# A change to a kernel

A Trainium2 kernel in Tile for eight cores. Each change is traced through the code before it is run; then its result is given, and at the end why.

## The inputs

From the reference program:

~~~python
kernel_name = 'mk_xattn_ffn_d1_seqx_r4_b780c4'
~~~

The reference program's inputs, by name, type and shape, before any split over the cores:

~~~text
x: bfloat16 [1, 2048, 256]
ctx_1024: bfloat16 [1, 1601, 256]
L0_xattn_Wq: bfloat16 [256, 256]
L0_xattn_bq: bfloat16 [256]
L0_xattn_Wk: bfloat16 [256, 256]
L0_xattn_bk: bfloat16 [256]
L0_xattn_Wv: bfloat16 [256, 256]
L0_xattn_bv: bfloat16 [256]
L0_xattn_Wo: bfloat16 [256, 256]
L0_xattn_bo: bfloat16 [256]
L0_ffn_w1: bfloat16 [1024, 256]
L0_ffn_b1: bfloat16 [1024]
L0_ffn_w2: bfloat16 [256, 1024]
L0_ffn_b2: bfloat16 [256]
~~~

## The kernel

This version passes the check below.

~~~python
import concourse.bass as bass
from concourse import mybir
from concourse.kernels.custom_comms.operand import get_peer_info
from concourse.libnrt import PhysicalAddress, logical_to_physical_core_id
from concourse.masks import make_identity
A = mybir.ActivationFunctionType
O = mybir.AluOpType
X = mybir.AxisListType.X
f32 = mybir.dt.float32
bf = mybir.dt.bfloat16
i32 = mybir.dt.int32
f16 = mybir.dt.float16
PSUM = bass.MemoryType.PSUM
S = 1601
NB = 13
NCH = 32
LAST = S - 12 * 128
MAGIC = 1536.0
BIG = 2.0**80
EPS = 1e-5
KQ = 1e-5 / 127
FLOOR1 = 1e-5 * EPS
FLOOR2 = 1e-5 * EPS**0.5
GROUPS = [list(range(8))]
def input_shard_spec():
    ax = ("core_a", "core_b", "hbm")
    return {
        "x": (None, ax, None),
        "L0_ffn_w1": (ax, None),
        "L0_ffn_w2": (None, ax),
    }
def kernel(tc, ins, outs):
    nc = tc.nc
    x, ctx = ins["x"], ins["ctx_1024"]
    wq, wk, wv, wo = (ins["L0_xattn_W" + c] for c in "qkvo")
    bq, bv, bo = (ins["L0_xattn_b" + c] for c in "qvo")
    w1, b1, w2, b2 = (ins["L0_ffn_" + n] for n in ("w1", "b1", "w2", "b2"))
    out = outs[0]
    with tc.sbuf_pool(name="sb", bufs=1) as p:
        def T(shape, dt, name):
            return p.tile(shape, dt, name=name)
        xs = T([128, 2, 256], bf, "xs")
        nc.sync.dma_start(out=xs[:], in_=x[0].rearrange("(p t) d -> p t d", t=2))
        brow = T([1, 3, 256], bf, "brow")
        wq_s = T([128, 2, 256], bf, "wq_s")
        wk_s = T([128, 2, 256], bf, "wk_s")
        nc.sync.dma_start(out=wq_s[:], in_=wq[:, :].rearrange("(k p) d -> p k d", p=128))
        nc.sync.dma_start(out=wk_s[:], in_=wk[:, :].rearrange("(k p) d -> p k d", p=128))
        cx = T([128, NB, 256], bf, "cx")
        for c in range(3):
            nc.sync.dma_start(
                out=cx[:, 4 * c : 4 * c + 4, :],
                in_=ctx[0, 512 * c : 512 * c + 512, :].rearrange("(j p) d -> p j d", p=128),
            )
            if c == 0:
                nc.sync.dma_start(out=brow[:, 0, :], in_=bq[None, :])
        nc.sync.dma_start(out=cx[:LAST, 12, :], in_=ctx[0, 1536:S, :])
        w1s = T([128, 256], bf, "w1s")
        w2s = T([128, 2, 128], bf, "w2s")
        nc.sync.dma_start(out=w1s[:], in_=w1[:, :])
        nc.sync.dma_start(out=w2s[:], in_=w2[:, :].rearrange("(k p) f -> p k f", p=128))
        wo_s = T([128, 2, 256], bf, "wo_s")
        wv_s = T([128, 2, 256], bf, "wv_s")
        nc.sync.dma_start(out=wo_s[:], in_=wo[:, :].rearrange("(k p) d -> p k d", p=128))
        nc.sync.dma_start(out=wv_s[:], in_=wv[:, :].rearrange("(k p) d -> p k d", p=128))
        nc.sync.dma_start(out=brow[:, 1, :], in_=bv[None, :])
        nc.sync.dma_start(out=brow[:, 2, :], in_=bo[None, :])
        b1r = T([128, 1024], bf, "b1r")
        nc.sync.dma_start(out=b1r[:], in_=b1[None, :].to_broadcast([128, 1024]))
        b2b = T([128, 256], bf, "b2b")
        G = nc.gpsimd
        idb = T([128, 128], bf, "idb")
        make_identity(nc, idb[:])
        warm = T([128, 512], bf, "warm")
        nc.vector.memset(warm[:], 0.0)
        tiny = T([128, 1], f32, "tiny")
        nc.scalar.activation(out=tiny[:], in_=warm[:, 0:1], func=A.Exp)
        mhalf = T([128, 2], f32, "mhalf")
        nc.vector.memset(mhalf[:], -0.5)
        magic = T([128, 1], f32, "magic")
        nc.vector.memset(magic[:], MAGIC)
        phalf = T([128, 1], f32, "phalf")
        nc.vector.memset(phalf[:], 0.5)
        mone = T([128, 1], f32, "mone")
        nc.vector.memset(mone[:], -1.0)
        nmagic = T([128, 1], f32, "nmagic")
        nc.vector.memset(nmagic[:], -MAGIC)
        onesb = T([128, 128], bf, "onesb")
        nc.vector.memset(onesb[:], 1.0)
        onesf = T([128, 128], f32, "onesf")
        nc.vector.memset(onesf[:], 1.0)
        idh = T([128, 128], f16, "idh")
        nbig = T([128, 128], bf, "nbig")
        ctxT = [T([128, 2, 512 if c < 3 else LAST], bf, f"ctxT{c}") for c in range(4)]
        xnT = [T([128, 2, 128], bf, f"xnT{t}") for t in range(2)]
        wqk = T([128, 2, 256], bf, "wqk")
        qb = T([128, 2], f32, "qb")
        qT = [T([128, 2, 128], bf, f"qT{t}") for t in range(2)]
        part = T([128, 2], f32, "part")
        junk = T([128, 256], f32, "junk")
        tot = T([128, 2], f32, "tot")
        totg = T([128, 8, 2], f32, "totg")
        wraw = T([128, 512], bf, "wraw")
        bcol = T([128, 4], bf, "bcol")
        woT = T([128, 2, 256], bf, "woT")
        wvo = T([128, 2, 256], bf, "wvo")
        bsum = T([128, 256], f32, "bsum")
        slot = T([128, 512], bf, "slot")
        every = T([128, 8, 512], bf, "every")
        xn = [T([128, 256], bf, f"xn{t}") for t in range(2)]
        rs = [T([128, 1], f32, f"rs{t}") for t in range(2)]
        mv = [T([128, 2], f32, f"mv{t}") for t in range(2)]
        P = [[T([128, 512 if c < 3 else LAST], bf, f"P{t}{c}") for c in range(4)] for t in range(2)]
        E = [T([128, 512 if c < 3 else LAST], f32, f"E{c}") for c in range(4)]
        MK = [T([128, 512 if c < 3 else LAST], bf, f"MK{c}") for c in range(4)]
        M8 = [T([128, 32], f32, f"M8{t}") for t in range(2)]
        NM = [T([128, 1], f32, f"NM{t}") for t in range(2)]
        FL = T([128, NCH], bf, "FL")
        FI = T([1, 4], i32, "FI")
        FX = T([128, 2], bf, "FX")
        cand = [T([128, NCH, 8], f32, f"cand{t}") for t in range(2)]
        cand2 = T([128, NCH * 8], f32, "cand2")
        rsum = [T([128, 4], f32, f"rsum{t}") for t in range(2)]
        res = [T([128, 7, 256], bf, f"res{t}") for t in range(2)]
        wk1 = T([128, S], f32, "wk1")
        wk2 = T([128, S], f32, "wk2")
        wkp = T([128, S], bf, "wkp")
        cnt = T([128, 1], f32, "cnt")
        pp_cm = tc.psum_pool(name="ps", bufs=1)
        pp = pp_cm.__enter__()
        def B(tag, shape, dt):
            return pp.tile(shape, dt, name="p" + tag, tag=tag, bufs=1)
        ENG = {mybir.EngineType.PE, mybir.EngineType.Activation, mybir.EngineType.DVE, mybir.EngineType.Pool}
        with tc.manual_schedule(engines=ENG):
            pwarm = B("x", [128, 512], f32)
            def dummy(n):
                for i in range(n):
                    nc.tensor.matmul(pwarm[:], warm[:, 0:128], warm[:], start=True, stop=True)
            def lnstat(t):
                st = T([128, 6], f32, f"st{t}")
                nc.vector.bn_stats(out=st[:], in_=xs[:, t, :])
                nc.vector.bn_aggr(out=mv[t][:], in_=st[:])
                nc.vector.tensor_scalar(out=rs[t][:], in0=mv[t][:, 1:2], scalar1=EPS, scalar2=None, op0=O.add)
                G.tensor_tensor(out=rs[t][:], in0=rs[t][:], in1=mhalf[:, 0:1], op=O.pow)
            pcs = {}
            def ctx_t(c, half=None):
                if half is None:
                    pc = B(("a2", "x", "b1", "x")[c], [128, 2, 512], bf)
                    js, off = range(4 if c < 3 else 1), 0
                else:
                    pc = B(("a2", "a1")[half], [128, 2, 256], bf)
                    js, off = range(2 * half, 2 * half + 2), 256 * half
                for j in js:
                    rows = 128 if c < 3 else LAST
                    for k in range(2):
                        nc.tensor.transpose(
                            pc[:, k, j * 128 - off : j * 128 - off + rows],
                            cx[:rows, 4 * c + j, k * 128 : (k + 1) * 128],
                            idb[:rows, :rows],
                        )
                pcs[c, half] = pc
            def ctx_e(c, eng, half=None):
                w = 512 if c < 3 else LAST
                pc = pcs[c, half]
                d = slice(0, w) if half is None else slice(256 * half, 256 * half + 256)
                src = pc[:, :, :w] if half is None else pc[:]
                if eng == "v":
                    nc.vector.tensor_copy(out=ctxT[c][:, :, d], in_=src)
                else:
                    nc.scalar.activation(out=ctxT[c][:, :, d], in_=src, func=A.Copy)
            def xn_(t):
                nc.vector.tensor_scalar(
                    out=xn[t][:], in0=xs[:, t, :], scalar1=mv[t][:, 0:1], scalar2=rs[t][:],
                    op0=O.subtract, op1=O.mult,
                )
            pxt, pqs = {}, {}
            def xn_t(t):
                pxt[t] = B("b2", [128, 2, 128], bf)
                for k in range(2):
                    nc.tensor.transpose(pxt[t][:, k, :], xn[t][:, k * 128 : (k + 1) * 128], idb[:])
            def proj(t):
                for j in range(2):
                    pq = pqs[t, j] = B(("b0", "r" if t == 0 else "x")[j], [128, 128], f32)
                    for k in range(2):
                        nc.tensor.matmul(
                            pq[:], wqk[:, k, j * 128 : (j + 1) * 128], xnT[t][:, k, :], start=k == 0, stop=k == 1
                        )
            def qt(t, engs):
                for j in range(2):
                    if engs[j] == "v":
                        nc.vector.tensor_scalar(
                            out=qT[t][:, j, :], in0=pqs[t, j][:], scalar1=1.0 / 16, scalar2=qb[:, j : j + 1],
                            op0=O.mult, op1=O.add,
                        )
                    else:
                        nc.scalar.activation(
                            out=qT[t][:, j, :], in_=pqs[t, j][:], func=A.Identity, scale=1.0 / 16,
                            bias=qb[:, j : j + 1],
                        )
            SC = [[None] * 4, [None] * 4]
            def score(t, c):
                w = 512 if c < 3 else LAST
                if c < 3:
                    tl = B("ab"[t] + str(c), [128, 512], f32)
                    SC[t][c] = tl[:, :]
                else:
                    SC[t][c] = R[:, 65 * t : 65 * t + 65]
                parts = [slice(0, 256), slice(256, 512)] if (t, c) == (0, 0) else [slice(0, w)]
                for i, d in enumerate(parts):
                    for k in range(2):
                        nc.tensor.matmul(
                            SC[t][c][:, d], qT[t][:, k, :], ctxT[c][:, k, d], start=k == 0 and i == 0, stop=k == 1,
                            skip_group_check=True,
                        )
            def scan_steps(t, c):
                n = 10 if c < 3 else 2
                w = 512 if c < 3 else LAST
                for i in range(n):
                    lo, hi = w * i // n, w * (i + 1) // n
                    nc.vector.max(out=cand[t][:, 10 * c + i, :], in_=SC[t][c][:, lo:hi])
                    yield
            def scan(t, c):
                for _ in scan_steps(t, c):
                    pass
            def top32(t):
                m8 = M8[t]
                src = cand[t][:].rearrange("p a b -> p (a b)")
                nc.vector.max(out=m8[:, 0:8], in_=src)
                yield
                for r in range(3):
                    nc.vector.match_replace(
                        out=cand2[:], in_to_replace=m8[:, 8 * r : 8 * r + 8], in_values=src, imm_value=-3.0e38
                    )
                    yield
                    src = cand2[:]
                    nc.vector.max(out=m8[:, 8 * r + 8 : 8 * r + 16], in_=src)
                    if r < 2:
                        yield
            def hidden(t):
                nc.vector.tensor_scalar(
                    out=FL[:], in0=cand[t][:, :, 7], scalar1=M8[t][:, 31:32], scalar2=None, op0=O.is_gt, op1=O.add,
                    accum_out=FX[:, t : t + 1],
                )
            dummy(4)
            dummy(2)
            lnstat(0)
            lnstat(1)
            G.tensor_scalar(out=nbig[:], in0=idb[:], scalar1=-BIG, scalar2=None, op0=O.mult)
            G.dma_start(out=b2b[:], in_=b2[None, :].to_broadcast([128, 256]))
            pw = B("r", [128, 2, 256], f32)
            for i in range(2):
                for o in range(2):
                    nc.tensor.matmul(
                        pw[:, i, :], wq_s[:, o, i * 128 : (i + 1) * 128], wk_s[:, o, :], start=o == 0, stop=o == 1
                    )
            nc.scalar.activation(out=wqk[:], in_=pw[:], func=A.Copy)
            xn_(0)
            pm = B("b1", [128, 512], f32)
            for i in range(2):
                nc.tensor.matmul(
                    pm[:, i : i + 1], brow[:, 0, i * 128 : (i + 1) * 128], onesb[0:1, 0:1], start=True, stop=True
                )
            nc.vector.tensor_copy(out=bcol[:, 0:2], in_=pm[:, 0:2])
            xn_t(0)
            nc.vector.tensor_copy(out=xnT[0][:], in_=pxt[0][:])
            for j in range(2):
                for o in range(2):
                    nc.tensor.matmul(
                        pm[:, 4 + j : 5 + j], wk_s[:, o, j * 128 : (j + 1) * 128], bcol[:, o : o + 1],
                        start=o == 0, stop=o == 1,
                    )
            nc.vector.tensor_scalar(out=qb[:], in0=pm[:, 4:6], scalar1=1.0 / 16, scalar2=None, op0=O.mult)
            ctx_t(0, 0)
            ctx_e(0, "v", 0)
            proj(0)
            ctx_t(0, 1)
            qt(0, "sv")
            ctx_e(0, "v", 1)
            xn_(1)
            ctx_t(1)
            ctx_e(1, "s")
            score(0, 0)
            ctx_t(2)
            xn_t(1)
            ctx_e(2, "s")
            scan(0, 0)
            score(0, 1)
            ctx_t(3)
            score(0, 2)
            nc.scalar.activation(out=xnT[1][:], in_=pxt[1][:], func=A.Copy)
            ctx_e(3, "s")
            proj(1)
            qt(1, "ss")
            R = B("r", [128, 512], f32)
            score(1, 3)
            score(0, 3)
            pt = B("x", [128, 512], bf)
            for k in range(2):
                nc.tensor.transpose(pt[:, k * 128 : k * 128 + 128], w1s[:, k * 128 : (k + 1) * 128], idb[:])
                nc.tensor.transpose(pt[:, 256 + k * 128 : 384 + k * 128], w2s[:, k, :], idb[:])
            nc.scalar.activation(out=junk[:], in_=w1s[:], func=A.Abs, accum_out=part[:, 0:1])
            nc.scalar.activation(out=junk[:], in_=w2s[:], func=A.Abs, accum_out=part[:, 1:2])
            nc.scalar.activation(out=wraw[:], in_=pt[:], func=A.Copy)
            scan(0, 1)
            scan(0, 2)
            scan(0, 3)
            scan_b = [scan_steps(1, c) for c in range(4)]
            next(scan_b[3])
            g_0 = top32(0)
            next(g_0)
            score(1, 0)
            pm = B("b2", [128, 512], f32)
            nc.tensor.matmul(pm[:, 0:2], onesf[:], part[:], start=True, stop=True)
            for i in range(2):
                nc.tensor.matmul(
                    pm[:, 2 + i : 3 + i], brow[:, 1, i * 128 : (i + 1) * 128], onesb[0:1, 0:1], start=True, stop=True
                )
            nc.scalar.activation(out=tot[:], in_=pm[:, 0:2], func=A.Copy)
            nc.scalar.activation(out=bcol[:, 2:4], in_=pm[:, 2:4], func=A.Copy)
            pt = B("x", [128, 2, 256], bf)
            for k in range(2):
                for c in range(2):
                    nc.tensor.transpose(
                        pt[:, k, c * 128 : c * 128 + 128], wo_s[:, c, k * 128 : (k + 1) * 128], idb[:]
                    )
            nc.scalar.activation(out=woT[:], in_=pt[:], func=A.Copy)
            nc.scalar.activation(out=NM[0][:], in_=M8[0][:, 0:1], func=A.Copy, scale=-1.0)
            score(1, 1)
            score(1, 2)
            pv = B("x", [128, 2, 256], f32)
            for k in range(2):
                for o in range(2):
                    nc.tensor.matmul(
                        pv[:, k, :], wv_s[:, o, k * 128 : (k + 1) * 128], woT[:, o, :], start=o == 0, stop=o == 1
                    )
            nc.scalar.activation(out=wvo[:], in_=pv[:], func=A.Copy)
            pb_ = R[:, 256:512]
            for o in range(2):
                nc.tensor.matmul(
                    pb_, bcol[:, 2 + o : 3 + o].to_broadcast([128, 128]), woT[:, o, :], start=False, stop=False,
                    skip_group_check=True,
                )
            nc.tensor.matmul(pb_, onesb[0:1, :], brow[:, 2, :], start=False, stop=True, skip_group_check=True)
            nc.scalar.activation(out=bsum[:], in_=pb_, func=A.Copy)
            def maskexp(t, cs):
                for c in cs:
                    nc.scalar.activation(out=MK[c][:], in_=SC[t][c], func=A.Relu, scale=-1.0, bias=M8[t][:, 31:32])
                    nc.tensor.matmul(SC[t][c], nbig[:], MK[c][:], start=False, stop=True, skip_group_check=True)
            def expsum(t, c):
                nc.scalar.activation(
                    out=P[t][c][:], in_=SC[t][c], func=A.Exp, bias=NM[t][:], accum_out=rsum[t][:, c : c + 1]
                )
            def keep_warm(n, bank="x"):
                pd = B(bank, [128, 512], f32)
                for i in range(n):
                    nc.tensor.matmul(pd[:], warm[:, 0:128], warm[:], start=True, stop=True)
            def one_scan():
                for g_ in scan_b:
                    try:
                        next(g_)
                        return True
                    except StopIteration:
                        pass
                return False
            def run(*gs):
                gs = list(gs)
                while gs:
                    for g_ in list(gs):
                        try:
                            next(g_)
                        except StopIteration:
                            gs.remove(g_)
            one_scan()
            for _ in g_0:
                one_scan()
            maskexp(0, range(4))
            while one_scan():
                pass
            Z = [[T([128, 1], f32, f"z{t}_{i}") for i in range(32)] for t in range(2)]
            def fill():
                hidden(0)
                yield
                nc.vector.tensor_copy(out=idh[:], in_=idb[:])
                yield
                nc.vector.tensor_reduce(out=Z[0][26][:], in_=rsum[0][:], axis=X, op=O.add)
                yield
                nc.vector.reciprocal(out=Z[0][27][:], in_=Z[0][26][:])
            def expe(c):
                nc.scalar.activation(out=E[c][:], in_=SC[1][c], func=A.Exp, bias=NM[1][:])
            g_t = top32(1)
            next(g_t)
            for c in range(4):
                expsum(0, c)
            nc.scalar.activation(out=NM[1][:], in_=M8[1][:, 0:1], func=A.Copy, scale=-1.0)
            run(g_t, fill())
            keep_warm(2)
            with tc.collective(replica_groups=GROUPS, shared_outs=[totg[:]], sems=1) as cc:
                inc = cc.remote_dma_broadcast_einops(totg[:], tot[:], remote_sem=cc.sems[0], repeat="R p f -> S p R f")
                cc.wait_inc(cc.sems[0], inc, acquire=[totg[:]])
            ws = T([128, 2], f32, "ws")
            ws4 = T([128, 4, 2], f32, "ws4")
            G.tensor_tensor(out=ws4[:], in0=totg[:, 0:4, :], in1=totg[:, 4:8, :], op=O.add)
            G.tensor_tensor(out=ws4[:, 0:2, :], in0=ws4[:, 0:2, :], in1=ws4[:, 2:4, :], op=O.add)
            G.tensor_tensor(out=ws[:], in0=ws4[:, 0, :], in1=ws4[:, 1, :], op=O.add)
            G.tensor_scalar(out=ws[:], in0=ws[:], scalar1=1.0 / 262144, scalar2=1e-5, op0=O.mult, op1=O.max)
            wsk = T([128, 1], f32, "wsk")
            G.tensor_scalar(out=wsk[:], in0=ws[:, 0:1], scalar1=KQ, scalar2=None, op0=O.mult)
            winv = T([128, 1], f32, "winv")
            idw = T([128, 128], f32, "idw")
            G.tensor_tensor(out=winv[:], in0=wsk[:], in1=mone[:], op=O.pow)
            hi = T([128, 2], f32, "hi")
            lo = T([128, 2], f32, "lo")
            G.tensor_scalar(out=hi[:], in0=ws[:], scalar1=0.5, scalar2=None, op0=O.mult)
            G.tensor_scalar(out=lo[:], in0=ws[:], scalar1=-0.5, scalar2=None, op0=O.mult)
            tn = T([128, 512], bf, "tn")
            xb = T([128, 2, 256], f32, "xb")
            for i in range(2):
                d = slice(256 * i, 256 * i + 256)
                G.tensor_scalar(out=slot[:, d], in0=wraw[:, d], scalar1=hi[:, i : i + 1], scalar2=None, op0=O.is_gt)
                G.tensor_scalar(out=tn[:, d], in0=wraw[:, d], scalar1=lo[:, i : i + 1], scalar2=None, op0=O.is_lt)
            G.tensor_tensor(out=slot[:, 0:512], in0=slot[:, 0:512], in1=tn[:], op=O.subtract)
            with tc.collective(replica_groups=GROUPS, shared_outs=[every[:]], sems=1) as cc:
                inc = cc.remote_dma_broadcast_einops(every[:], slot[:], remote_sem=cc.sems[0], repeat="R p f -> S p R f")
                G.tensor_scalar(out=idw[:], in0=idb[:], scalar1=winv[:], scalar2=None, op0=O.mult)
                for t in range(2):
                    G.tensor_tensor(out=xb[:, t, :], in0=xs[:, t, :], in1=bsum[:], op=O.add)
                cc.wait_inc(cc.sems[0], inc, acquire=[every[:]])
            w1T = every[:, :, 0:256].rearrange("p r (k f) -> p k r f", k=2)
            w2T = every[:, :, 256:512]
            ys = [T([128, 256], bf, f"y{t}") for t in range(2)]
            TG = [("a0", "a1", "a2", "x"), ("b0", "b1", "b2", "r")]
            PT = [T([128, NB, 128], bf, f"PT{t}") for t in range(2)]
            D = [{} for _ in range(2)]
            sms = [T([128, 32], f32, f"sm{t}") for t in range(2)]
            x1s = [T([128, 256], f32, f"x1{t}") for t in range(2)]
            x1bs = [T([128, 256], f32, f"x1b{t}") for t in range(2)]
            cens = [T([128, 256], f32, f"cen{t}") for t in range(2)]
            q1s = [T([128, 256], f16, f"q1{t}") for t in range(2)]
            q1Ts = [T([128, 2, 128], bf, f"q1T{t}") for t in range(2)]
            dgs = [T([128, 128], bf, f"dg{t}") for t in range(2)]
            ges = [T([128, 1024], f32, f"ge{t}") for t in range(2)]
            sqs = [T([128, 512], bf, f"sq{h}") for h in range(2)]
            q2s = [T([128, 1024], f16, f"q2{t}") for t in range(2)]
            q2Ts = [T([128, 8, 128], bf, f"q2T{t}") for t in range(2)]
            V = nc.vector
            def pt_t(t, c):
                if c < 3:
                    D[t]["pb", c] = B(TG[t][c], [128, 5, 128], bf)
                pb = D[t]["pb", min(c, 2)]
                if c < 3:
                    for j in range(4):
                        nc.tensor.transpose(pb[:, j, :], P[t][c][:, j * 128 : j * 128 + 128], idb[:])
                else:
                    nc.tensor.transpose(pb[:LAST, 4, :], P[t][3][:], idb[:])
            def pt_e(t, c, eng):
                pb = D[t]["pb", c]
                prs = [(PT[t][:, 4 * c : 4 * c + 4, :], pb[:, 0:4, :])]
                if c == 2:
                    prs.append((PT[t][:LAST, 12, :], pb[:LAST, 4, :]))
                for o_, i_ in prs:
                    if eng == "v":
                        V.tensor_copy(out=o_, in_=i_)
                    else:
                        nc.scalar.activation(out=o_, in_=i_, func=A.Copy)
            uTs = [T([128, 2, 128], bf, f"uT{t}") for t in range(2)]
            def attn(t, c, pu=None):
                if c == 0:
                    if pu is None:
                        pu = D[t]["pu"] = B(TG[t][0], [128, 2, 128], f32)
                pu = D[t]["pu"] if pu is None else pu
                for j in range(4 * c, 4 * c + 4 if c < 2 else NB):
                    rows = 128 if j < 12 else LAST
                    for dk in range(2):
                        nc.tensor.matmul(
                            pu[:, dk, :], cx[:rows, j, dk * 128 : (dk + 1) * 128], PT[t][:rows, j, :],
                            start=j == 0 and dk == 0, stop=j == NB - 1 and dk == 1, skip_group_check=True,
                        )
            def ut(t, eng):
                if eng == "v":
                    V.tensor_copy(out=uTs[t][:], in_=D[t]["pu"][:])
                else:
                    nc.scalar.activation(out=uTs[t][:], in_=D[t]["pu"][:], func=A.Copy)
            def proj_o(t):
                D[t]["pa"] = B(TG[t][1], [128, 512], f32)
                for k in range(2):
                    nc.tensor.matmul(
                        D[t]["pa"][:, 0:256], uTs[t][:, k, :], wvo[:, k, :], start=k == 0, stop=k == 1
                    )
            def s_rinv(t):
                V.tensor_reduce(out=Z[t][26][:], in_=rsum[t][:], axis=X, op=O.add)
                V.reciprocal(out=Z[t][27][:], in_=Z[t][26][:])
            def s_x1(t):
                V.scalar_tensor_tensor(
                    out=x1s[t][:], in0=D[t]["pa"][:, 0:256], scalar=Z[t][27][:], in1=xb[:, t, :], op0=O.mult, op1=O.add
                )
            def s_ln(t, stats=True):
                z = Z[t]
                if stats:
                    V.bn_stats(out=sms[t][:, 0:6], in_=x1s[t][:])
                    yield
                V.bn_aggr(out=sms[t][:, 6:8], in_=sms[t][:, 0:6])
                yield
                V.tensor_scalar(
                    out=z[9][:], in0=sms[t][:, 7:8], scalar1=(1.0 + EPS) * KQ * KQ, scalar2=(EPS * KQ) ** 2,
                    op0=O.mult, op1=O.add,
                )
                G.tensor_tensor(out=z[10][:], in0=z[9][:], in1=phalf[:], op=O.pow)
                G.tensor_tensor(out=z[15][:], in0=z[9][:], in1=mhalf[:, 0:1], op=O.pow)
                yield
                V.tensor_scalar(out=cens[t][:], in0=x1s[t][:], scalar1=sms[t][:, 6:7], scalar2=None, op0=O.subtract)
                yield
                V.tensor_reduce(out=z[8][:], in_=cens[t][:], axis=X, op=O.max, apply_absolute_value=True)
            def s_q1(t):
                z = Z[t]
                V.tensor_scalar(
                    out=z[11][:], in0=z[8][:], scalar1=FLOOR1, scalar2=1.0 / 127, op0=O.max, op1=O.mult
                )
                yield
                V.reciprocal(out=z[12][:], in_=z[11][:])
                G.tensor_scalar(
                    out=z[13][:], in0=z[11][:], scalar1=z[15][:], scalar2=wsk[:], op0=O.mult, op1=O.mult
                )
                G.tensor_scalar(
                    out=dgs[t][:], in0=idw[:], scalar1=z[12][:], scalar2=z[10][:], op0=O.mult, op1=O.mult
                )
                yield
                V.tensor_scalar(out=q1s[t][:], in0=cens[t][:], scalar1=z[12][:], scalar2=MAGIC, op0=O.mult, op1=O.add)
            def s_x1b(t):
                G.tensor_tensor(out=x1bs[t][:], in0=x1s[t][:], in1=b2b[:], op=O.add)
            def s_q1t(t, eng):
                pb = B(TG[t][1], [128, 2, 128], f16)
                for k in range(2):
                    nc.tensor.transpose(pb[:, k, :], q1s[t][:, k * 128 : (k + 1) * 128], idh[:])
                if eng == "v":
                    V.tensor_scalar(out=q1Ts[t][:], in0=pb[:], scalar1=-MAGIC, scalar2=None, op0=O.add)
                else:
                    nc.scalar.activation(out=q1Ts[t][:], in_=pb[:], func=A.Identity, bias=nmagic[:])
            def ffn1(t, h):
                ph = D[t]["ph", h] = B(TG[t][2 + h], [128, 512], f32)
                for k in range(2):
                    nc.tensor.matmul(
                        ph[:], q1Ts[t][:, k, :], w1T[:, k, 4 * h : 4 * h + 4, :], start=k == 0, stop=False
                    )
            def ffn1b(t, h):
                nc.tensor.matmul(
                    D[t]["ph", h][:], dgs[t][:], b1r[:, 512 * h : 512 * h + 512], start=False, stop=True
                )
            def gelu(t, h):
                d = slice(512 * h, 512 * h + 512)
                nc.scalar.activation(out=ges[t][:, d], in_=D[t]["ph", h][:], func=A.Gelu, scale=Z[t][13][:])
            def gsq(t, h, eng="s"):
                d = slice(512 * h, 512 * h + 512)
                if eng == "s":
                    nc.scalar.activation(
                        out=sqs[h][:], in_=ges[t][:, d], func=A.Square, scale=1.0 / 32, accum_out=Z[t][18 + h][:]
                    )
                else:
                    V.scalar_tensor_tensor(
                        out=sqs[h][:], in0=ges[t][:, d], scalar=1.0 / 1024, in1=ges[t][:, d], op0=O.mult, op1=O.mult,
                        accum_out=Z[t][18 + h][:],
                    )
            def gmax(t, h):
                d = slice(512 * h, 512 * h + 512)
                V.tensor_reduce(out=Z[t][16 + h][:], in_=ges[t][:, d], axis=X, op=O.max, apply_absolute_value=True)
            def s_q2a(t):
                z = Z[t]
                V.tensor_scalar(
                    out=z[23][:], in0=z[16][:], scalar1=FLOOR2, scalar2=1.0 / 127, op0=O.max, op1=O.mult
                )
            def s_q2(t):
                z = Z[t]
                V.tensor_scalar(
                    out=z[22][:], in0=z[17][:], scalar1=1.0 / 127, scalar2=z[23][:], op0=O.mult, op1=O.max
                )
                yield
                V.reciprocal(out=z[25][:], in_=z[22][:])
            def s_ms(t):
                z = Z[t]
                V.tensor_scalar(out=z[20][:], in0=z[18][:], scalar1=EPS, scalar2=z[19][:], op0=O.add, op1=O.add)
                G.tensor_tensor(out=z[21][:], in0=z[20][:], in1=mhalf[:, 0:1], op=O.pow)
            def s_q2b(t, cols):
                z = Z[t]
                n = 0
                for eng, w in cols:
                    if eng in "vg":
                        (V if eng == "v" else G).tensor_scalar(
                            out=q2s[t][:, n : n + w], in0=ges[t][:, n : n + w], scalar1=z[25][:], scalar2=MAGIC,
                            op0=O.mult, op1=O.add,
                        )
                    else:
                        nc.scalar.activation(
                            out=q2s[t][:, n : n + w], in_=ges[t][:, n : n + w], func=A.Identity, scale=z[25][:],
                            bias=magic[:],
                        )
                    n += w
            def s_a2(t):
                z = Z[t]
                V.tensor_scalar(
                    out=z[30][:], in0=z[21][:], scalar1=z[22][:], scalar2=ws[:, 1:2], op0=O.mult, op1=O.mult
                )
            def s_q2p(t, h):
                pb = D[t]["p2", h] = B(TG[t][h], [128, 4, 128], f16)
                for r in range(4):
                    nc.tensor.transpose(pb[:, r, :], q2s[t][:, 512 * h + 128 * r : 512 * h + 128 * r + 128], idh[:])
            def s_q2t(t, h, lo, hi, eng):
                src = D[t]["p2", h][:, lo - 4 * h : hi - 4 * h, :]
                if eng == "v":
                    V.tensor_scalar(out=q2Ts[t][:, lo:hi, :], in0=src, scalar1=-MAGIC, scalar2=None, op0=O.add)
                else:
                    nc.scalar.activation(out=q2Ts[t][:, lo:hi, :], in_=src, func=A.Identity, bias=nmagic[:])
            def ffn2(t, lo, hi):
                if lo == 0:
                    D[t]["pf"] = B(TG[t][2], [128, 512], f32)
                for r in range(lo, hi):
                    nc.tensor.matmul(
                        D[t]["pf"][:, 0:256], q2Ts[t][:, r, :], w2T[:, r, :], start=r == 0, stop=r == 7
                    )
            def s_y(t):
                V.scalar_tensor_tensor(
                    out=ys[t][:], in0=D[t]["pf"][:, 0:256], scalar=Z[t][30][:], in1=x1bs[t][:], op0=O.mult, op1=O.add
                )
            def stt(c):
                V.scalar_tensor_tensor(
                    out=P[1][c][:], in0=SC[1][c], scalar=M8[1][:, 31:32], in1=E[c][:],
                    op0=O.is_ge, op1=O.mult, accum_out=rsum[1][:, c : c + 1],
                )
            def recount(t):
                for c in range(4):
                    w = 512 if c < 3 else LAST
                    sc = B(("a0", "a2", "b2", "r")[c], [128, 512], f32)[:, :w]
                    for k in range(2):
                        nc.tensor.matmul(sc, qT[t][:, k, :], ctxT[c][:, k, :], start=k == 0, stop=k == 1)
                    nc.scalar.activation(out=wk1[:, 512 * c : 512 * c + w], in_=sc, func=A.Copy)
                V.tensor_scalar(
                    out=wkp[:], in0=wk1[:], scalar1=M8[t][:, 31:32], scalar2=-32.0, op0=O.is_ge, op1=O.add,
                    accum_out=cnt[:],
                )
                pc = B("x", [128, 512], f32)
                nc.tensor.matmul(pc[0:1, 0:1], onesf[:, 0:1], cnt[:], start=True, stop=True)
                nc.scalar.activation(out=FI[:, 3:4], in_=pc[0:1, 0:1], func=A.Copy)
            def redo(t):
                src = wk1
                V.max(out=M8[t][:, 0:8], in_=src[:])
                for r in range(3):
                    V.match_replace(
                        out=wk2[:], in_to_replace=M8[t][:, 8 * r : 8 * r + 8], in_values=src[:], imm_value=-3.0e38
                    )
                    src = wk2
                    V.max(out=M8[t][:, 8 * r + 8 : 8 * r + 16], in_=src[:])
                nc.scalar.activation(out=NM[t][:], in_=M8[t][:, 0:1], func=A.Copy, scale=-1.0)
                nc.scalar.activation(out=wk2[:], in_=wk1[:], func=A.Exp, bias=NM[t][:])
                V.scalar_tensor_tensor(
                    out=wkp[:], in0=wk1[:], scalar=M8[t][:, 31:32], in1=wk2[:], op0=O.is_ge, op1=O.mult,
                    accum_out=Z[t][26][:],
                )
                V.reciprocal(out=Z[t][27][:], in_=Z[t][26][:])
                for lo, hi in ((0, 8), (8, 13)):
                    pb = B("x", [128, 8, 128], bf)
                    for j in range(lo, hi):
                        rows = 128 if j < 12 else LAST
                        nc.tensor.transpose(pb[:rows, j - lo, :], wkp[:, 128 * j : 128 * j + rows], idb[:])
                    n = min(hi, 12) - lo
                    nc.scalar.activation(out=PT[t][:, lo : lo + n, :], in_=pb[:, 0:n, :], func=A.Copy)
                nc.scalar.activation(out=PT[t][:LAST, 12, :], in_=pb[:LAST, 4, :], func=A.Copy)
                pu = D[t]["pu"] if t else B("a0", [128, 2, 128], f32)
                for c in range(3):
                    attn(t, c, pu)
                if t == 0:
                    nc.scalar.activation(out=uTs[t][:], in_=pu[:], func=A.Copy)
                    for k in range(2):
                        nc.tensor.matmul(
                            D[t]["pa"][:, 0:256], uTs[t][:, k, :], wvo[:, k, :], start=k == 0, stop=k == 1
                        )
                    s_x1(0)
                    run(s_ln(0))
            E_ = mybir.EngineType
            def flags(i):
                return nc.values_load(
                    FI[0:1, i : i + 1], engines=[E_.PE, E_.Activation, E_.DVE, E_.Pool], min_val=0, max_val=1 << 18,
                    skip_runtime_bounds_check_because="only compared with zero",
                )
            for c in range(4):
                pt_t(0, c)
            pt_e(0, 0, "s")
            pt_e(0, 1, "s")
            expe(0)
            stt(0)
            pt_e(0, 2, "s")
            expe(1)
            stt(1)
            expe(2)
            stt(2)
            for c in range(3):
                attn(0, c)
            pt_t(1, 0)
            ut(0, "s")
            expe(3)
            stt(3)
            pt_t(1, 1)
            pt_e(1, 0, "s")
            pt_e(1, 1, "v")
            proj_o(0)
            hidden(1)
            pt_t(1, 2)
            pt_t(1, 3)
            pt_e(1, 2, "s")
            attn(1, 0)
            V.tensor_reduce(out=Z[1][26][:], in_=rsum[1][:], axis=X, op=O.add)
            s_x1(0)
            V.reciprocal(out=Z[1][27][:], in_=Z[1][26][:])
            V.bn_stats(out=sms[0][:, 0:6], in_=x1s[0][:])
            def fi_copy():
                V.tensor_copy(out=FI[:, 0:3], in_=pf_[0:1, 0:3])
                yield
            pf_ = B("x", [128, 512], f32)
            nc.tensor.matmul(pf_[0:1, 0:2], onesb[:, 0:1], FX[:], start=True, stop=True)
            for t in range(2):
                nc.tensor.matmul(pf_[0:1, 2:3], onesb[:, 0:1], FX[:, t : t + 1], start=t == 0, stop=t == 1)
            attn(1, 1)
            attn(1, 2)
            run(fi_copy(), s_ln(0, False))
            rv = flags(2)
            with tc.If(rv > 0):
                for t in range(2):
                    rt = flags(t)
                    with tc.If(rt > 0):
                        recount(t)
                        ru = flags(3)
                        with tc.If(ru > 0):
                            redo(t)
            ut(1, "s")
            nc.scalar.activation(out=tiny[:], in_=E[3][:, 0:1], func=A.Gelu)
            proj_o(1)
            keep_warm(4, "b0")
            g_q = s_q1(0)
            next(g_q)
            next(g_q)
            s_x1(1)
            s_x1b(0)
            run(g_q, s_ln(1))
            s_q1t(0, "s")
            ffn1(0, 0)
            ffn1b(0, 0)
            gelu(0, 0)
            ffn1(0, 1)
            ffn1b(0, 1)
            gelu(0, 1)
            run(s_q1(1))
            s_q1t(1, "v")
            s_x1b(1)
            ffn1(1, 0)
            ffn1b(1, 0)
            gmax(0, 0)
            ffn1(1, 1)
            ffn1b(1, 1)
            keep_warm(1, "a2")
            gsq(0, 0)
            gsq(0, 1)
            gmax(0, 1)
            s_q2a(0)
            gelu(1, 0)
            gelu(1, 1)
            g_q = s_q2(0)
            next(g_q)
            run(g_q)
            s_q2b(0, (("v", 512), ("g", 512)))
            s_ms(0)
            gmax(1, 0)
            gmax(1, 1)
            s_q2a(1)
            run(s_q2(1))
            s_q2p(0, 0)
            s_q2p(0, 1)
            s_q2t(0, 0, 0, 4, "s")
            s_q2t(0, 1, 4, 8, "s")
            s_q2b(1, (("v", 512), ("g", 512)))
            gsq(1, 0)
            gsq(1, 1)
            ffn2(0, 0, 6)
            s_q2p(1, 0)
            ffn2(0, 6, 8)
            s_q2p(1, 1)
            s_a2(0)
            s_q2t(1, 0, 0, 4, "v")
            s_y(0)
            s_q2t(1, 1, 4, 8, "v")
            s_ms(1)
            s_a2(1)
            ffn2(1, 0, 8)
            s_y(1)
        pp_cm.__exit__(None, None, None)
        ov = out[0].rearrange("(r p t) d -> t p r d", r=8, t=2)
        with tc.collective(replica_groups=GROUPS, shared_outs=[r_[:] for r_ in res], sems=2) as cc:
            cc.wait_entry_barrier(synchronizes=[])
            for t in range(2):
                for arm in tc.SwitchCoreId([mybir.EngineType.Pool, mybir.EngineType.SP], n=128):
                    r = arm.logical % 8
                    cores = [
                        PhysicalAddress.from_phys(
                            logical_to_physical_core_id(arm.logical - r + i), node_id=arm.node_id_4
                        )
                        for i in range(8)
                    ]
                    if r == 0:
                        nc.sync.dma_start(out=ov[t][:, 0], in_=ys[t][:])
                        total = sum(get_peer_info(c, arm.pa).peer_dma_mask.bit_count() for c in cores[1:])
                        cc.wait_inc(cc.sems[t], total, acquire=[res[t][:]])
                        nc.sync.dma_start(out=ov[t][:, 1:8], in_=res[t][:])
                    else:
                        peer = get_peer_info(arm.pa, cores[0])
                        cc.remote_dma(
                            res[t][:, r - 1, :], ys[t][:], remote_sem=cc.sems[t], pid=peer.peer_pid,
                            routing_id=peer.peer_routing_id, dma_engine_mask=peer.peer_dma_mask,
                        )
~~~

## The check

Each version is built for the chip and then run in the instruction-level simulator with its race detector on. The run must end, and the outputs must be finite and agree with the reference within bounds. A version can fail by a data race, a semaphore race, a deadlock, NaN or inf, wrong values, a read of memory that it has not written, or a refusal by the build. The simulator fills memory that was never written with NaN and refuses most reads of bytes that still belong to an earlier tile. Tile gives a tile its slot at its first write; tiles of one tag take their slots in the order in which the code first writes them, while other ready work may be reordered; a deadlock over slots is found when the kernel is built.

## Change 1, to the kernel above

~~~diff
--- before.py
+++ after.py
@@ -606,6 +606,10 @@
                 src = D[t]["p2", h][:, lo - 4 * h : hi - 4 * h, :]
                 if eng == "v":
                     V.tensor_scalar(out=q2Ts[t][:, lo:hi, :], in0=src, scalar1=-MAGIC, scalar2=None, op0=O.add)
+                elif eng == "g":
+                    G.tensor_scalar(
+                        out=q2Ts[t][:, lo:hi, :], in0=src, scalar1=1.0, scalar2=-MAGIC, op0=O.mult, op1=O.add
+                    )
                 else:
                     nc.scalar.activation(out=q2Ts[t][:, lo:hi, :], in_=src, func=A.Identity, bias=nmagic[:])
             def ffn2(t, lo, hi):
@@ -732,12 +736,10 @@
             nc.scalar.activation(out=tiny[:], in_=E[3][:, 0:1], func=A.Gelu)
             proj_o(1)
             keep_warm(4, "b0")
-            g_q = s_q1(0)
-            next(g_q)
-            next(g_q)
+            run(s_q1(0))
             s_x1(1)
             s_x1b(0)
-            run(g_q, s_ln(1))
+            run(s_ln(1))
             s_q1t(0, "s")
             ffn1(0, 0)
             ffn1b(0, 0)
@@ -746,45 +748,42 @@
             ffn1b(0, 1)
             gelu(0, 1)
             run(s_q1(1))
+            gmax(0, 0)
             s_q1t(1, "v")
             s_x1b(1)
             ffn1(1, 0)
             ffn1b(1, 0)
-            gmax(0, 0)
+            s_q2a(0)
+            gmax(0, 1)
             ffn1(1, 1)
             ffn1b(1, 1)
             keep_warm(1, "a2")
             gsq(0, 0)
             gsq(0, 1)
-            gmax(0, 1)
-            s_q2a(0)
             gelu(1, 0)
             gelu(1, 1)
-            g_q = s_q2(0)
-            next(g_q)
-            run(g_q)
+            run(s_q2(0))
             s_q2b(0, (("v", 512), ("g", 512)))
             s_ms(0)
             gmax(1, 0)
+            s_q2a(1)
             gmax(1, 1)
-            s_q2a(1)
             run(s_q2(1))
             s_q2p(0, 0)
             s_q2p(0, 1)
             s_q2t(0, 0, 0, 4, "s")
-            s_q2t(0, 1, 4, 8, "s")
+            s_q2t(0, 1, 4, 8, "g")
             s_q2b(1, (("v", 512), ("g", 512)))
             gsq(1, 0)
             gsq(1, 1)
-            ffn2(0, 0, 6)
+            ffn2(0, 0, 8)
             s_q2p(1, 0)
-            ffn2(0, 6, 8)
             s_q2p(1, 1)
             s_a2(0)
+            s_y(0)
             s_q2t(1, 0, 0, 4, "v")
-            s_y(0)
+            s_ms(1)
             s_q2t(1, 1, 4, 8, "v")
-            s_ms(1)
             s_a2(1)
             ffn2(1, 0, 8)
             s_y(1)
~~~

### Trace

**Step 1. The diff, hunk by hunk.**
- Hunk 1: `s_q2t` gains an arm `elif eng == "g"` that issues `G.tensor_scalar` with `in0=src`, writing `q2Ts[t][:, lo:hi, :]`, multiply by 1.0, add -1536.
- Hunk 2: `s_q1(0)` runs to its end before `s_x1(1)`; `s_ln(1)` then runs alone.
- Hunk 3: `gmax(0, 0)` moves before `s_q1t(1, "v")`.
- Hunk 3: `s_q2a(0)` and `gmax(0, 1)` move between `ffn1b(1, 0)` and `ffn1(1, 1)`.
- Hunk 3: `run(s_q2(0))` replaces the two-part drive; `s_q2a(1)` moves ahead of `gmax(1, 1)`.
- Hunk 3: `s_q2t(0, 1, 4, 8, "s")` becomes `"g"`.
- Hunk 3: `ffn2(0, 0, 6)` and `ffn2(0, 6, 8)` merge into `ffn2(0, 0, 8)` before `s_q2p(1, 0)`.
- Hunk 3: `s_y(0)` and `s_ms(1)` move one place earlier among the vector work.

**Step 2. The new arm's operands.** `src = D[t]["p2", h][:, lo - 4 * h : hi - 4 * h, :]`. For t=0, h=1, lo=4, hi=8 this is `D[0]["p2", 1][:, 0:4, :]`. Which memory holds it? `s_q2p` sets `pb = D[t]["p2", h] = B(TG[t][h], [128, 4, 128], f16)`. `B` calls `pp.tile`, and `pp` is entered from `tc.psum_pool(name="ps", bufs=1)`. `TG[0][1]` is `"a1"`, so the source is a PSUM tile of 4 × 128 × 2 = 1024 bytes per partition.

The engine is `G = nc.gpsimd`. Is that arm reached? The changed call `s_q2t(0, 1, 4, 8, "g")` stands in straight-line Python with no `if` around it, so the instruction is emitted on every build.

The Trainium skill's PSUM page states that GpSimd has neither read nor write access to PSUM, and that a GpSimd instruction with a PSUM operand fails the compiler back end's verifier with "GPSIMD Instructions cannot access PSUM". The operand is illegal for its engine. No scheduling choice alters that, since `G` names the engine outright and does not leave it to Tile.

**Step 3. Do other Pool instructions already take PSUM?** The other `G` calls are a useful contrast. `s_x1b` reads `x1s` and `b2b`, both made by `T`, in SBUF. `s_q2b` with "g" reads `ges[t]` and writes `q2s[t]`, both SBUF. `xb` is built from `xs` and `bsum`; `bsum` was first copied out of `pb_` by `nc.scalar.activation`. The `z[10]`, `z[13]`, `z[15]`, `z[21]` and `dgs` operations take `Z`, `idw`, `wsk`, all SBUF. So the new arm is the only Pool instruction with a PSUM operand, and the finding of step 2 rests on a real difference.

**Step 4. Hunk 2, the generator order.** Originally two `next(g_q)` calls issue `z[11]`, `z[12]`, `z[13]`, `dgs`, and the rest, `q1s[0]`, is issued by `run(g_q, s_ln(1))`, ahead of the instructions of `s_ln(1)`. Now `run(s_q1(0))` issues all three parts first. `q1s[0]` reads `cens[0]` and `z[12]`, written by `s_ln(0, False)` and the preceding part. Does `s_ln(1)` still follow the write of `x1s[1]`? `s_x1(1)` comes before `run(s_ln(1))`, so the read in `V.bn_stats` has its producer. Same instructions, only regrouped.

**Step 5. `gmax(0, 0)`, `s_q2a(0)`, `gmax(0, 1)`.** `gmax(0, 0)` reads `ges[0][:, 0:512]`, written by `gelu(0, 0)`, which precedes it. `gmax(0, 1)` reads `ges[0][:, 512:1024]`, written by `gelu(0, 1)`, also earlier than both. `s_q2a(0)` reads only `z[16]`, the product of `gmax(0, 0)`. It now precedes `gmax(0, 1)`, which writes `z[17]`, and no use of `z[17]` occurs until `s_q2`. These moves keep every producer ahead of its reader.

Might the vector queue wait on something behind it? `s_q1t(1, "v")` reads a PE transpose into tag `"b1"` of `q1s[1]`, which `run(s_q1(1))` issued earlier on the vector engine. `gmax(0, 0)` in front needs only `gelu(0, 0)`, which needs `ffn1(0, 0)` and `ffn1b(0, 0)` on PE, already issued. There is no cycle.

**Step 6. `s_q2a(1)` before `gmax(1, 1)`.** `s_q2a(1)` reads `z[16]` of t=1, written by `gmax(1, 0)` in the line above. `s_q2(1)` reads `z[17]` and `z[23]`, both written by then. Closed by `run(s_q2(1))` coming after both lines.

**Step 7. The merged `ffn2(0, 0, 8)`.** At `lo == 0` it allocates `B("a2", [128, 512], f32)` and issues eight matmuls with `start=r == 0, stop=r == 7`. `q2Ts[0]` rows 0 to 3 come from the scalar arm, rows 4 to 7 from the new Pool arm. `s_q2p(1, 0)` takes tag `"b0"` and `s_q2p(1, 1)` tag `"b1"`, so no slot is shared with `"a2"`. Could PE block while Pool waits on PE? The Pool queue holds the `"g"` half of `s_q2b(0)`, `s_ms(0)`, then the new arm, then the `"g"` half of `s_q2b(1)`. The arm needs only `s_q2p(0, 1)`, issued earlier on PE. By ordering alone there is no deadlock.

**Step 8. `s_y(0)` and `s_ms(1)` earlier.** `s_y(0)` reads `D[0]["pf"]` after `ffn2(0, 0, 8)`, `z[30]` after `s_a2(0)`, and `x1bs[0]` after `s_x1b(0)`. In front of `s_q2t(1, 0, 0, 4, "v")` it makes the vector queue wait for PE's eighth matmul, which does not depend on that later vector copy. `s_ms(1)` reads `z[18]` and `z[19]` of t=1, from `gsq(1, 0)` and `gsq(1, 1)`, both issued before. `s_a2(1)` still follows `s_ms(1)`. These close.

**Step 9. Weighing.** The arithmetic of the new arm would be equivalent: `src * 1.0 - 1536`, the same as the scalar arm's `A.Identity` with `bias=nmagic[:]`. The values are therefore not the issue. The reorderings leave every read behind its write and no bank is newly shared. What remains is the one certain fault: a GpSimd instruction whose `in0` is the PSUM tile of tag `"a1"`. It is present on every schedule and is met as the kernel is built, before any simulated access could race or give a wrong value. The forecast is a refusal by the build.

Verdict before the run: the build refuses it (chance of passing: 2 in 100).

### Result

The version was refused by the build.

~~~text
ValueError: I-996 (InstTensorScalarPtr): ins[0], tensor 'pa1_990', is in PSUM, which the Pool engine (nc.gpsimd) cannot read or write, and the compiler refuses it. Issue this instruction on nc.vector or nc.scalar, or give it a tensor in SBUF
~~~

## Trying a fix

Step 2 found this fault. The message's `ins[0]` is `in0=src`, and its tensor `pa1_990` is the tile of tag `"a1"` behind `D[0]["p2", 1]`, read through `G`. Since `src` is PSUM for every `t` and `h`, both the arm and its call must go; the existing `"v"` arm keeps the move off ScalarE.

~~~diff
--- before.py
+++ after.py
@@ -607,8 +607,4 @@
                 if eng == "v":
                     V.tensor_scalar(out=q2Ts[t][:, lo:hi, :], in0=src, scalar1=-MAGIC, scalar2=None, op0=O.add)
-                elif eng == "g":
-                    G.tensor_scalar(
-                        out=q2Ts[t][:, lo:hi, :], in0=src, scalar1=1.0, scalar2=-MAGIC, op0=O.mult, op1=O.add
-                    )
                 else:
                     nc.scalar.activation(out=q2Ts[t][:, lo:hi, :], in_=src, func=A.Identity, bias=nmagic[:])
@@ -773,5 +769,5 @@
             s_q2p(0, 1)
             s_q2t(0, 0, 0, 4, "s")
-            s_q2t(0, 1, 4, 8, "g")
+            s_q2t(0, 1, 4, 8, "v")
             s_q2b(1, (("v", 512), ("g", 512)))
             gsq(1, 0)
~~~

VectorE may read the f16 PSUM tile, and t=1 already uses this arm. Its queue now waits for `s_q2p(0, 1)` before its half of `s_q2b(1)`. That transpose needs only `q2s[0]`, written by earlier instructions on VectorE and Pool, so no cycle forms. The later `ffn2(0, 0, 8)` and `s_y(0)` keep their producers in front. No tile or count changes. A second fault hidden by the refusal is the small remaining risk. Chance of passing: 94 in 100.

The patched version passed the check.

The pass confirms that the refusal is gone; the patched version was not run on a chip. The patch cures the fault but gives up the evacuation on Pool; ScalarE's arm would also serve. "both the arm and its call must go" is too strong: only the call issues the instruction. "needs only `q2s[0]`" omits `idh` and the freed `"a1"` slot, neither of which closes a cycle. No run tested the arm's deletion alone.

## Why change 1 failed

The deciding rule is that Pool can neither read nor write PSUM. The message itself gives it, and the Trainium skill's PSUM page states the same. Before the change this call used `"s"`, and the calls for t=1 used `"s"`'s neighbour `"v"`, so only ScalarE and VectorE, which can both read PSUM, ever evacuated a `p2` tile.

On a chip. The build refuses this version, so no program exists and nothing reaches a chip.

The trace in hindsight. The forecast was right, and step 2 decided it: it followed `src` through `B` to the PSUM pool and named the engine as fixed by `G`. Step 3 rightly found the other Pool compute instructions to take SBUF operands only. The refusal by itself did not test the ordering arguments of steps 4 to 8. The patched version keeps all of those moves and passed, which bears them out together, with the evacuation on VectorE in place of Pool; no run tested any one of them alone.

To carry over. When a change hands an evacuation or any other compute step to `nc.gpsimd`, trace each operand back to the pool that made it: a tile from a PSUM pool is refused there, however sound the ordering and the arithmetic are.
